# A change to a kernel

A Trainium2 kernel in raw Bass. Each change is traced through the code before it is run; then its result is given, and at the end why.

## The inputs

From the reference program:

~~~python
kernel_name = 'mk_dlrm_tower_d1_rec_r8_64daf3'
~~~

The reference program's inputs, by name, type and shape:

~~~text
r_dense_output: float32 [2048, 128]
ids: int32 [2048, 26]
tbl_0: float32 [12500, 128]
tbl_1: float32 [1250, 128]
tbl_2: float32 [125000, 128]
tbl_3: float32 [1000, 128]
tbl_4: float32 [12500, 128]
tbl_5: float32 [1000, 128]
tbl_6: float32 [1000, 128]
tbl_7: float32 [1000, 128]
tbl_8: float32 [1000, 128]
tbl_9: float32 [1250, 128]
tbl_10: float32 [1250, 128]
tbl_11: float32 [1000, 128]
tbl_12: float32 [12500, 128]
tbl_13: float32 [12500, 128]
tbl_14: float32 [1250, 128]
tbl_15: float32 [1000, 128]
tbl_16: float32 [12500, 128]
tbl_17: float32 [12500, 128]
tbl_18: float32 [1000, 128]
tbl_19: float32 [1250, 128]
tbl_20: float32 [1000, 128]
tbl_21: float32 [12500, 128]
tbl_22: float32 [1250, 128]
tbl_23: float32 [12500, 128]
tbl_24: float32 [1250, 128]
tbl_25: float32 [1250, 128]
W_top1: float32 [607, 512]
b_top1: float32 [512]
W_top2: float32 [512, 256]
b_top2: float32 [256]
W_top3: float32 [256, 1]
~~~

## The kernel

This version passes the check below.

~~~python
from contextlib import ExitStack
import concourse.bass as bass
import numpy as np
from concourse import mybir
P = 128
B, D = 2048, 128
TABLES = 26
SLOTS = TABLES + 1
TILES = B // P
BLOCK_TILES = 4
BLOCKS = TILES // BLOCK_TILES
BLOCK = BLOCK_TILES * P
PAIR = 2 * P
ONEHOT_TABLES = [3, 5, 6, 7, 8, 11]
GATHERED = [t for t in range(TABLES) if t not in ONEHOT_TABLES]
ONE, GATH = len(ONEHOT_TABLES), len(GATHERED)
SLOT_TABLES = GATHERED + ONEHOT_TABLES
VOCAB = 1000
CHUNKS = 8
CHUNK_ROWS = VOCAB // CHUNKS
HALF = CHUNKS // 2
HALVES = 2
ONEHOT_BUFFERS = 3
UNITS_OH = 2 * ONE
FILLS = UNITS_OH // 2
START_FILLS = ONE // 2 + 1
assert ONE == 6, "the order of the steps below counts on it"
BESIDE = [ONE - 2, ONE - 4]
TR_SLOTS = 1 + GATH
TR_GROUPS = [range(s, min(s + 4, TR_SLOTS)) for s in range(0, TR_SLOTS, 4)]
SHARE = 4
STRIDE = P // SHARE
SIDE = SLOTS - 1
ROWS = STRIDE * (SHARE - 1) + SIDE
QUADS = P // SHARE
GRAM_UNIT = 8
UNITS = QUADS // GRAM_UNIT
PAIRS = SLOTS * (SLOTS - 1) // 2
COLUMNS = -(-(PAIRS + 1) // 3) * 3
KP = COLUMNS // 3
H1, H2 = 512, 256
N1 = H1 // P
PARTS = {False: {1: (0, BLOCK_TILES)}, True: {0: (0, 2), 1: (2, 2)}}
PAIR_UNITS = 4
SPLIT_PRODUCTS = [(0, 0), (1, 0), (0, 1)]
BANKS = 3
def turns(last):
    single, double = [], []
    for h in range(2):
        v = h * ONE
        gathers = not (last and h == 1)
        single += [("slots", 2 * h, g) for g in range(len(TR_GROUPS))]
        single += [("onehot", v + x) for x in range(2) if gathers]
        single += [("slots", 2 * h + 1, g) for g in range(len(TR_GROUPS))]
        single += [("onehot", v + x) for x in range(2, ONE) if gathers]
        double += [("gram", t, u) for t in (2 * h, 2 * h + 1) for u in range(UNITS)]
        if h in PARTS[last]:
            first, tiles = PARTS[last][h]
            single += [("pairsT", first, k) for k in range(3)] + [("h2", first, m) for m in range(tiles // 2)]
            double += [("pairs", first, n) for n in range(PAIR_UNITS)] + [("h1", first, n) for n in range(2)]
    mailboxes = {f"bank{k}": single[k::BANKS] for k in range(BANKS)}
    return mailboxes | {f"banks{k}": double[k::2] for k in range(2)}
USES = {last: turns(last) for last in (False, True)}
MAILBOXES = list(USES[False])
MAILBOX_OF = {last: {use: m for m in MAILBOXES for use in USES[last][m]} for last in (False, True)}
START_USES = {m: len(range(int(m[-1]), ONE, BANKS)) if m.startswith("bank") and m[:5] != "banks" else 0
              for m in MAILBOXES}
def pair_base(g):
    return g * (g - 1) // 2
def unit_slots(n):
    slots = list(range(8 * n + 1, min(8 * n + 9, SLOTS)))
    half = len(slots) // 2
    return [(g, k if k < half else 4 + k - half) for k, g in enumerate(slots)]
def build(nc, dense, ids, ids_t, tables, w1, w2, b2, w3, y):
    f32, f32r, f16, i32 = mybir.dt.float32, mybir.dt.float32r, mybir.dt.float16, mybir.dt.int32
    ALU = mybir.AluOpType
    ACT = mybir.ActivationFunctionType
    dense_v = dense.rearrange("(p t) d -> p t d", t=TILES)
    ids_v = ids.rearrange("(p t) f -> p t f", t=TILES)
    ctx = ExitStack()
    with ctx:
        def sb(name, shape, dt=f32):
            return ctx.enter_context(nc.sbuf_tensor(name, shape, dt))
        def sem(name):
            return ctx.enter_context(nc.semaphore(name))
        emb = sb("emb", [P, BLOCK_TILES, TR_SLOTS, D])
        emb_t = sb("emb_t", [P, 2, P, STRIDE])
        staged = sb("staged", [P, 2, P, ONE])
        ids_sb = sb("ids_sb", [P, BLOCK_TILES, TABLES], i32)
        hi = sb("hi", [CHUNK_ROWS, ONE, CHUNKS, D], f32r)
        lo = sb("lo", [CHUNK_ROWS, ONE, CHUNKS, D], f32r)
        onehot = sb("onehot", [CHUNK_ROWS, ONEHOT_BUFFERS, HALF, PAIR], f32r)
        ids_f = sb("ids_f", [ONE, B], f16)
        pick = sb("pick", [ONE, ONE], f16)
        row_i = sb("row_i", [P, CHUNKS], i32)
        row_f = sb("row_f", [P, CHUNKS])
        ident = sb("ident", [P, P])
        gram = sb("gram", [P, BLOCK_TILES, QUADS, SIDE])
        pairs = sb("pairs", [P, SHARE, COLUMNS])
        top_in = sb("top_in", [P, 4, 2, BLOCK], f32r)
        w1_sb = [sb(f"w1_{part}", [P, 4, H1], f32r) for part in ("hi", "lo")]
        w2_sb = [sb(f"w2_{part}", [P, N1, H2], f32r) for part in ("hi", "lo")]
        w3_sb = sb("w3_sb", [P, H2])
        b2_sb = sb("b2_sb", [P, H2])
        h2 = sb("h2", [P, 2, H2])
        y_block = sb("y_block", [P, BLOCK_TILES])
        y_sb = sb("y_sb", [P, TILES])
        dense_in = [top_in[:, 0, a, :] for a in range(2)]
        pairs_in = [top_in[0:KP, 1:4, a, :] for a in range(2)]
        h1_in = [[top_in[:, k, a, :] for k in (1, 2, 0, 3)] for a in range(2)]
        emb_t_row = emb_t[:, :, :, :].rearrange("p a b c -> p (a b c)")
        raw = emb_t_row[0:CHUNK_ROWS, 0:ONE * CHUNKS * D].rearrange("p (k c d) -> p k c d", k=ONE, c=CHUNKS)
        ids_raw = emb_t_row[0:ONE, ONE * CHUNKS * D:ONE * CHUNKS * D + B].bitcast(i32)
        w2_raw = emb[:, 2, :, :].rearrange("p s d -> p (s d)")[:, 0:N1 * H2].rearrange("p (k n) -> p k n", k=N1)
        w1_raw = emb[:, 3, :, :].rearrange("p s d -> p (s d)")[:, 0:5 * H1].rearrange("p (k n) -> p k n", k=5)
        bank_ps = [ctx.enter_context(nc.psum_tensor(f"bank_ps{k}", [P, 4, P], f32)) for k in range(BANKS)]
        ids_ps = ctx.enter_context(nc.psum_tensor("ids_ps", [P, 2, PAIR], f32))
        gram_ps = [ctx.enter_context(nc.psum_tensor(f"gram_ps{k}", [P, GRAM_UNIT, P], f32)) for k in range(2)]
        ids_ready = [sem(f"ids_ready{i}") for i in range(BLOCK_TILES)]
        dense_ready = [sem(f"dense_ready{i}") for i in range(BLOCK_TILES)]
        gathered = [sem(f"gathered{i}") for i in range(BLOCK_TILES)]
        raw_ready = [sem(f"raw_ready{k}") for k in range(ONE)]
        ids_t_ready = sem("ids_t_ready")
        w1_ready = sem("w1_ready")
        w2_ready = sem("w2_ready")
        vectors_ready = sem("vectors_ready")
        hi_made = sem("hi_made")
        lo_made = sem("lo_made")
        ids_f_made = sem("ids_f_made")
        zeroed = sem("zeroed")
        consts_made = sem("consts_made")
        rows_made = sem("rows_made")
        pads_made = sem("pads_made")
        w1_summed = sem("w1_summed")
        w_hi_made = sem("w_hi_made")
        w_lo_made = sem("w_lo_made")
        dense_hi_made = sem("dense_hi_made")
        dense_lo_made = sem("dense_lo_made")
        pairs_hi_made = sem("pairs_hi_made")
        h1_hi_made = sem("h1_hi_made")
        ids_spread = sem("ids_spread")
        onehot_ready = sem("onehot_ready")
        onehot_used = sem("onehot_used")
        moved = sem("moved")
        h2_biased = sem("h2_biased")
        h2_folded = sem("h2_folded")
        y_ready = sem("y_ready")
        y_stored = sem("y_stored")
        gather_begun, spread_begun = sem("gather_begun"), sem("spread_begun")
        full = {m: sem(f"{m}_full") for m in MAILBOXES}
        taken = {m: sem(f"{m}_taken") for m in MAILBOXES}
        takers = {m: 2 if m.startswith("banks") else 1 for m in MAILBOXES}
        def wait_full(eng, at, use):
            b, last = at
            m = MAILBOX_OF[last][use]
            filled = [[x for x in USES[z][m] if x[0] != "onehot"] for z in (False, last)]
            eng.wait_ge(full[m], b * len(filled[0]) + (filled[1].index(use) + 1))
        def takes(at, use, more):
            b, last = at
            m = MAILBOX_OF[last][use]
            return b * (takers[m] * len(USES[False][m])) \
                + takers[m] * (START_USES[m] + USES[last][m].index(use) + more)
        def wait_empty(eng, at, use):
            eng.wait_ge(taken[MAILBOX_OF[at[1]][use]], takes(at, use, 1))
        def wait_taken(eng, at, use):
            eng.wait_ge(taken[MAILBOX_OF[at[1]][use]], takes(at, use, 2))
        def halves(at, v):
            return at[0] * (HALVES * UNITS_OH) + HALVES * (ONE + v)
        def bank(at, use):
            m = MAILBOX_OF[at[1]][use]
            return bank_ps[int(m[-1])], full[m], taken[m]
        def banks(at, use):
            m = MAILBOX_OF[at[1]][use]
            return gram_ps[int(m[-1])], full[m], taken[m]
        def row(ps):
            return ps.rearrange("n g c -> n (g c)")
        block = ctx.enter_context(nc.Block())
        def load_raw(eng, k):
            table = tables[ONEHOT_TABLES[k]].rearrange("(p c) d -> p c d", c=CHUNKS)
            for rows in (slice(0, 112), slice(112, CHUNK_ROWS)):
                eng.dma_start(raw[rows, k, :, :], table[rows, :, :]).then_inc(raw_ready[k], 16)
        @block.sync
        def _(sp):
            def load_tile(t, i):
                sp.dma_start(ids_sb[:, i:i + 1, :], ids_v[:, bass.ds(t, 1), :]).then_inc(ids_ready[i], 16)
                sp.dma_start(emb[:, i, 0:1, :], dense_v[:, bass.ds(t, 1), :]).then_inc(dense_ready[i], 16)
            load_tile(0, 0)
            for k in range(1, ONE, 2):
                load_raw(sp, k)
            load_tile(1, 1)
            sp.dma_start(w2_raw, w2.rearrange("(k p) n -> p k n", p=P)).then_inc(w2_ready, 16)
            sp.dma_start(w1_raw[:, 3, :], w1[0:D, :]).then_inc(w1_ready, 16)
            sp.dma_start(w1_raw[:, 4, :], w1[D + COLUMNS:D + COLUMNS + D, :]).then_inc(w1_ready, 16)
            sp.dma_start(w1_raw[0:KP, 0:3, :], w1[D:D + COLUMNS, :].rearrange("(k p) n -> p k n", p=KP))\
              .then_inc(w1_ready, 16)
            for i, parts in ((2, 1), (3, 3)):
                sp.wait_ge(w_hi_made, parts)
                sp.wait_ge(w_lo_made, parts)
                load_tile(i, i)
            with sp.Fori(1, BLOCKS) as b:
                for i in range(BLOCK_TILES):
                    wait_taken(sp, (b - 1, False), ("slots", i, len(TR_GROUPS) - 1))
                    load_tile(b * BLOCK_TILES + i, i)
            sp.wait_ge(y_ready, BLOCKS + 1)
            sp.dma_start(y.rearrange("(p t) o -> p (t o)", t=TILES), y_sb[:, :]).then_inc(y_stored, 16)
            sp.wait_ge(y_stored, 16)
        @block.gpsimd
        def _(pool):
            pool.memset(ident[:, :], 0.0).then_inc(zeroed, 1)
            pool.memset(pick[:, :], 0.0).then_inc(zeroed, 1)
            pool.iota(row_i[:, :], pattern=[[1, CHUNKS]], base=0, channel_multiplier=CHUNKS).then_inc(consts_made, 1)
            pool.wait_ge(zeroed, 2)
            pool.affine_select(out=ident[:, :], in_=ident[:, :], compare_op=ALU.not_equal, fill=1.0, base=0,
                               pattern=[[-1, P]], channel_multiplier=1).then_inc(consts_made, 1)
            pool.affine_select(out=pick[:, :], in_=pick[:, :], compare_op=ALU.not_equal, fill=1.0, base=0,
                               pattern=[[-1, ONE]], channel_multiplier=1).then_inc(consts_made, 1)
            with pool.Fori(0, BLOCKS) as b:
                for i in range(BLOCK_TILES):
                    pool.wait_ge(ids_ready[i], b * 16 + 16)
                    pool.sem_inc(gather_begun, 1)
                    for s, t in enumerate(GATHERED):
                        pool.indirect_dma_start(
                            emb[:, i, 1 + s, :], None, tables[t],
                            bass.IndirectOffsetOnAxis(ap=ids_sb[:, i, t:t + 1], axis=0),
                        ).then_inc(gathered[i], 16)
        @block.scalar
        def _(act):
            act.dma_start(ids_raw, ids_t).then_inc(ids_t_ready, 16)
            for k in range(0, ONE, 2):
                load_raw(act, k)
            act.dma_start(b2_sb[:, :], b2.rearrange("(a n) -> a n", a=1).to_broadcast([P, H2])).then_inc(vectors_ready, 16)
            act.dma_start(w3_sb[:, :], w3.rearrange("(a n) o -> a (n o)", a=1).to_broadcast([P, H2]))\
               .then_inc(vectors_ready, 16)
            for k in range(ONE):
                act.wait_ge(raw_ready[k], 32)
                act.activation(hi[:, k, :, :], raw[:, k, :, :], ACT.Copy).then_inc(hi_made, 1)
            def stage(ps, u, free):
                act.activation(staged[:, :, :, u], ps[:, 0:2, :], ACT.Copy).then_inc(free, 1)
            for u in range(ONE):
                act.wait_ge(onehot_used, HALVES * (u + 1))
                stage(bank_ps[u % BANKS], u, taken[f"bank{u % BANKS}"])
            act.wait_ge(w2_ready, 16)
            act.activation(w2_sb[0][:, :, :], w2_raw, ACT.Copy).then_inc(w_hi_made, 1)
            act.wait_ge(w1_ready, 3 * 16)
            act.activation(w1_sb[0][0:KP, 0:3, :], w1_raw[0:KP, 0:3, :], ACT.Copy).then_inc(w_hi_made, 1)
            act.wait_ge(w1_summed, 1)
            act.activation(w1_sb[0][:, 3, :], w1_raw[:, 3, :], ACT.Copy).then_inc(w_hi_made, 1)
            act.wait_ge(pads_made, 3)
            def run_block(at):
                def take_onehot(v):
                    ps, _, free = bank(at, ("onehot", v))
                    act.wait_ge(onehot_used, halves(at, v + 1))
                    stage(ps, v % ONE, free)
                def move_staged(i):
                    act.activation(emb_t[:, i % 2, :, TR_SLOTS:SLOTS], staged[:, i % 2, :, :], ACT.Copy)\
                       .then_inc(moved, 1)
                def take_slots(i):
                    for g, slots in enumerate(TR_GROUPS):
                        use = ("slots", i, g)
                        ps, _, free = bank(at, use)
                        wait_full(act, at, use)
                        if g == 0:
                            act.activation(dense_in[0][:, i * P:(i + 1) * P], ps[:, 0, :], ACT.Copy)\
                               .then_inc(dense_hi_made, 1)
                        n = len(slots)
                        act.activation(emb_t[:, i % 2, :, slots[0]:slots[0] + n],
                                       ps[:, 0:n, :].rearrange("d f p -> d p f"), ACT.Copy).then_inc(free, 1)
                def take_gram(i, u):
                    use = ("gram", i, u)
                    ps, _, free = banks(at, use)
                    wait_full(act, at, use)
                    for j in (0, 1):
                        last = act.activation(
                            gram[STRIDE * j:STRIDE * j + SIDE, i, u * GRAM_UNIT:(u + 1) * GRAM_UNIT, :],
                            ps[STRIDE * j:STRIDE * j + SIDE, :, j * SIDE:(j + 1) * SIDE], ACT.Copy)
                    last.then_inc(free, 1)
                def take_pairs(first, tiles):
                    lanes = tiles * QUADS
                    for n in range(PAIR_UNITS):
                        use = ("pairs", first, n)
                        ps, _, free = banks(at, use)
                        wait_full(act, at, use)
                        for g, place in (x for x in unit_slots(n) if x[1] < 4):
                            last = act.activation(
                                pairs[0:lanes, :, pair_base(g):pair_base(g + 1)],
                                ps[0:lanes, place, :].rearrange("q (j f) -> q j f", j=SHARE)[:, :, 0:g], ACT.Copy)
                        last.then_inc(free, 1)
                def split_first_in(first, tiles):
                    lanes = tiles * QUADS
                    for k in range(3):
                        use = ("pairsT", first, k)
                        ps, _, _ = bank(at, use)
                        wait_full(act, at, use)
                        act.activation(pairs_in[0][:, k, 0:tiles * P].rearrange("k (q j) -> k q j", j=SHARE),
                                       ps[0:KP, :, 0:lanes].rearrange("k j q -> k q j"), ACT.Copy)\
                           .then_inc(pairs_hi_made, 1)
                def first_relu(first, tiles):
                    for n in range(2):
                        use = ("h1", first, n)
                        ps, _, _ = banks(at, use)
                        wait_full(act, at, use)
                        for k in range(2):
                            act.activation(h1_in[0][2 * n + k][:, 0:tiles * P],
                                           row(ps[:, 4 * k:4 * k + 4, :])[:, 0:tiles * P], ACT.Relu)\
                               .then_inc(h1_hi_made, 1)
                for h in range(2):
                    i, v = 2 * h, h * ONE
                    more = not (at[1] and h == 1)
                    top = h in PARTS[at[1]]
                    take_slots(i)
                    wait_taken(act, at, ("slots", i, len(TR_GROUPS) - 1))
                    move_staged(i)
                    move_staged(i + 1)
                    if more:
                        act.wait_ge(moved, at[0] * BLOCK_TILES + (i + 2))
                        take_onehot(v)
                    take_gram(i, 0)
                    take_gram(i, 1)
                    if more:
                        take_onehot(v + 1)
                    take_gram(i, 2)
                    take_slots(i + 1)
                    take_gram(i, 3)
                    beside = BESIDE[h] if more else 0
                    for u in range(UNITS):
                        if u < beside:
                            take_onehot(v + 2 + u)
                        take_gram(i + 1, u)
                    if top and not at[1]:
                        take_onehot(v + ONE - 2)
                    if top:
                        take_pairs(*PARTS[at[1]][h])
                        if not at[1]:
                            take_onehot(v + ONE - 1)
                        split_first_in(*PARTS[at[1]][h])
                        first_relu(*PARTS[at[1]][h])
            with act.Fori(0, BLOCKS - 1) as b:
                run_block((b, False))
            run_block((BLOCKS - 1, True))
        @block.vector
        def _(dve):
            dve.wait_ge(ids_t_ready, 16)
            dve.tensor_copy(ids_f[:, :], ids_raw).then_inc(ids_f_made, 1)
            dve.wait_ge(ids_f_made, 1)
            dve.memset(gram[:, :, :, :], 0.0).then_inc(pads_made, 1)
            dve.wait_ge(consts_made, 3)
            dve.tensor_copy(row_f[:, :], row_i[:, :]).then_inc(rows_made, 1)
            dve.wait_ge(rows_made, 1)
            def make_onehot(k, s, n):
                dve.tensor_tensor(
                    onehot[:, n % ONEHOT_BUFFERS, :, :],
                    ids_ps[0:CHUNK_ROWS, k, :].unsqueeze(1).to_broadcast([CHUNK_ROWS, HALF, PAIR]),
                    row_f[0:CHUNK_ROWS, s * HALF:(s + 1) * HALF].unsqueeze(2)
                    .to_broadcast([CHUNK_ROWS, HALF, PAIR]),
                    ALU.is_equal).then_inc(onehot_ready, 1)
            for u in range(ONE):
                dve.wait_ge(hi_made, u + 1)
                dve.tensor_tensor(lo[:, u, :, :], raw[:, u, :, :], hi[:, u, :, :].bitcast(f32), ALU.subtract)\
                   .then_inc(lo_made, 1)
                dve.wait_ge(ids_spread, u // 2 + 1)
                for s in range(HALVES):
                    n = HALVES * u + s
                    if n >= ONEHOT_BUFFERS:
                        dve.wait_ge(onehot_used, n + 1 - ONEHOT_BUFFERS)
                    make_onehot(u % 2, s, n)
            dve.wait_ge(lo_made, ONE)
            dve.memset(emb_t[:, :, :, SLOTS:STRIDE], 0.0).then_inc(pads_made, 1)
            dve.memset(pairs[:, :, PAIRS:PAIRS + 1], 1.0)
            dve.memset(pairs[:, :, PAIRS + 1:COLUMNS], 0.0).then_inc(pads_made, 1)
            def next_onehot(at, v, s):
                if v >= (ONE if at[1] else UNITS_OH + 2):
                    return
                if v % 2 == 0 and s == 0:
                    dve.wait_ge(ids_spread, at[0] * FILLS + (START_FILLS + v // 2))
                dve.wait_ge(onehot_used, halves(at, v) + (s + 1 - ONEHOT_BUFFERS))
                make_onehot(v % 2, s, HALVES * (ONE + v) + s)
            next_onehot((0, False), 0, 0)
            next_onehot((0, False), 0, 1)
            next_onehot((0, False), 1, 0)
            dve.wait_ge(w_hi_made, 1)
            dve.tensor_tensor(w2_sb[1][:, :, :], w2_raw, w2_sb[0][:, :, :].bitcast(f32), ALU.subtract)\
               .then_inc(w_lo_made, 1)
            dve.wait_ge(w1_ready, 3 * 16)
            dve.tensor_tensor(w1_raw[:, 3, :], w1_raw[:, 3, :], w1_raw[:, 4, :], ALU.add).then_inc(w1_summed, 1)
            dve.wait_ge(w_hi_made, 2)
            dve.tensor_tensor(w1_sb[1][0:KP, 0:3, :], w1_raw[0:KP, 0:3, :], w1_sb[0][0:KP, 0:3, :].bitcast(f32),
                              ALU.subtract).then_inc(w_lo_made, 1)
            dve.wait_ge(w_hi_made, 3)
            dve.wait_ge(w1_summed, 1)
            dve.tensor_tensor(w1_sb[1][:, 3, :], w1_raw[:, 3, :], w1_sb[0][:, 3, :].bitcast(f32), ALU.subtract)\
               .then_inc(w_lo_made, 1)
            dve.wait_ge(vectors_ready, 2 * 16)
            def run_block(at):
                def take_gram(i, u):
                    use = ("gram", i, u)
                    ps, _, free = banks(at, use)
                    wait_full(dve, at, use)
                    for j in (2, 3):
                        last = dve.tensor_copy(
                            gram[STRIDE * j:STRIDE * j + SIDE, i, u * GRAM_UNIT:(u + 1) * GRAM_UNIT, :],
                            ps[STRIDE * j:STRIDE * j + SIDE, :, j * SIDE:(j + 1) * SIDE])
                    last.then_inc(free, 1)
                def split_dense(i):
                    dve.wait_ge(dense_hi_made, at[0] * BLOCK_TILES + (i + 1))
                    wait_taken(dve, at, ("slots", i, 0))
                    dve.tensor_tensor(dense_in[1][:, i * P:(i + 1) * P], emb_t[:, i % 2, :, 0],
                                      dense_in[0][:, i * P:(i + 1) * P].bitcast(f32), ALU.subtract)\
                       .then_inc(dense_lo_made, 1)
                def take_pairs(first, tiles):
                    lanes = tiles * QUADS
                    for n in range(PAIR_UNITS):
                        use = ("pairs", first, n)
                        ps, _, free = banks(at, use)
                        wait_full(dve, at, use)
                        for g, place in (x for x in unit_slots(n) if x[1] >= 4):
                            last = dve.tensor_copy(
                                pairs[0:lanes, :, pair_base(g):pair_base(g + 1)],
                                ps[0:lanes, place, :].rearrange("q (j f) -> q j f", j=SHARE)[:, :, 0:g])
                        last.then_inc(free, 1)
                def split_first_in(first, tiles):
                    lanes = tiles * QUADS
                    for k in range(3):
                        ps, _, free = bank(at, ("pairsT", first, k))
                        dve.wait_ge(pairs_hi_made, at[0] * 3 + (3 * (first // 2 if at[1] else 0) + k + 1))
                        hi_part, lo_part = (pairs_in[a][:, k, 0:tiles * P].rearrange("k (q j) -> k q j", j=SHARE)
                                            for a in range(2))
                        dve.tensor_tensor(lo_part, ps[0:KP, :, 0:lanes].rearrange("k j q -> k q j"),
                                          hi_part.bitcast(f32), ALU.subtract).then_inc(free, 1)
                def first_relu(first, tiles):
                    for n in range(2):
                        ps, _, free = banks(at, ("h1", first, n))
                        for k in range(2):
                            dve.wait_ge(h1_hi_made, at[0] * 4 + (4 * (first // 2 if at[1] else 0) + 2 * n + k + 1))
                            last = dve.scalar_tensor_tensor(
                                h1_in[1][2 * n + k][:, 0:tiles * P], row(ps[:, 4 * k:4 * k + 4, :])[:, 0:tiles * P],
                                0.0, h1_in[0][2 * n + k][:, 0:tiles * P].bitcast(f32), ALU.max, ALU.subtract)
                        last.then_inc(free, 2)
                def last_layers(first, tiles):
                    for m in range(tiles // 2):
                        use = ("h2", first, m)
                        ps, _, free = bank(at, use)
                        wait_full(dve, at, use)
                        dve.wait_ge(h2_folded, at[0] * BLOCK_TILES + (first + 2 * m + 1))
                        dve.tensor_tensor(h2[:, :, :], ps[:, :, :].rearrange("p (t a) c -> p t (a c)", t=2),
                                          b2_sb[:, :].unsqueeze(1).to_broadcast([P, 2, H2]), ALU.add).then_inc(free, 1)
                        wait_taken(dve, at, use)
                        for k in range(2):
                            tile = first + 2 * m + k
                            dve.scalar_tensor_tensor(h2[:, k, :], h2[:, k, :], 0.0, w3_sb[:, :], ALU.max, ALU.mult,
                                                     accum_out=y_block[:, tile:tile + 1]).then_inc(h2_folded, 1)
                    dve.wait_ge(h2_folded, at[0] * BLOCK_TILES + (first + tiles + 1))
                    dve.tensor_copy(y_sb[:, bass.ds(at[0] * BLOCK_TILES + first, tiles)],
                                    y_block[:, first:first + tiles]).then_inc(y_ready, 1)
                for h in range(2):
                    i, v = 2 * h, h * ONE
                    more = not (at[1] and h == 1)
                    top = h in PARTS[at[1]]
                    def make(*which):
                        for x, s in which:
                            if more:
                                next_onehot(at, v + x, s)
                    split_dense(i)
                    make((1, 1))
                    take_gram(i, 0)
                    make((2, 0))
                    take_gram(i, 1)
                    make((2, 1), (3, 0))
                    take_gram(i, 2)
                    split_dense(i + 1)
                    take_gram(i, 3)
                    make((3, 1))
                    take_gram(i + 1, 0)
                    make((4, 0), (4, 1))
                    if h == 0:
                        make((5, 0))
                        take_gram(i + 1, 1)
                        make((5, 1))
                        take_gram(i + 1, 2)
                        make((6, 0), (6, 1))
                        take_gram(i + 1, 3)
                        make((7, 0))
                    else:
                        take_gram(i + 1, 1)
                        make((5, 0))
                        take_gram(i + 1, 2)
                        take_gram(i + 1, 3)
                        make((5, 1))
                    if top:
                        part = PARTS[at[1]][h]
                        ordinary = not at[1]
                        take_pairs(*part)
                        if ordinary:
                            make((6, 0))
                        split_first_in(*part)
                        if ordinary:
                            make((6, 1), (7, 0))
                        first_relu(*part)
                        last_layers(*part)
            dve.sem_inc(h2_folded, 1)
            with dve.Fori(0, BLOCKS - 1) as b:
                run_block((b, False))
            run_block((BLOCKS - 1, True))
        @block.tensor
        def _(pe):
            for m in MAILBOXES:
                pe.sem_inc(taken[m], takers[m])
            pe.wait_ge(consts_made, 3)
            pe.wait_ge(ids_f_made, 1)
            def spread(k, table, pair):
                return pe.matmul(ids_ps[:, k, :], pick[:, table:table + 1].to_broadcast([ONE, P]), ids_f[:, bass.ds(pair * PAIR, PAIR)],
                                 start=True, stop=True)
            def multiply(ps, u, n):
                for s in range(HALVES):
                    for c in range(HALF):
                        for part in (hi, lo):
                            chunk = s * HALF + c
                            last = pe.matmul(row(ps[:, 0:2, :]), part[:, u, chunk, :],
                                             onehot[:, (n + s) % ONEHOT_BUFFERS, c, :],
                                             start=chunk == 0 and part is hi, stop=chunk == CHUNKS - 1 and part is lo)
                    last.then_inc(onehot_used, 1)
                    if s == 0:
                        yield
            for u in range(ONE):
                if u == 0:
                    spread(0, 0, 0)
                    spread(1, 1, 0).then_inc(ids_spread, 1)
                elif u % 2 and u + 1 < ONE:
                    pe.wait_ge(onehot_ready, HALVES * (u + 1))
                    for k in range(2):
                        if u + 1 + k < ONE:
                            last = spread(k, u + 1 + k, 0)
                    last.then_inc(ids_spread, 1)
                pe.wait_ge(lo_made, u + 1)
                pe.wait_ge(taken[f"bank{u % BANKS}"], u // BANKS + 1)
                pe.wait_ge(onehot_ready, HALVES * u + 1)
                for _ in multiply(bank_ps[u % BANKS], u, HALVES * u):
                    pe.wait_ge(onehot_ready, HALVES * u + 2)
            pe.wait_ge(onehot_ready, HALVES * ONE)
            spread(0, 0, 1)
            spread(1, 1, 1).then_inc(ids_spread, 1)
            pe.wait_ge(pads_made, 3)
            def run_block(at):
                b, is_last = at
                def next_ids(v):
                    pe.wait_ge(onehot_ready, halves(at, v))
                    pe.sem_inc(spread_begun, 1)
                    for k in range(2):
                        if not is_last or v + k < ONE:
                            last = spread(k, (v + k) % ONE, b * 2 + (1 + (v + k) // ONE))
                    last.then_inc(ids_spread, 1)
                def onehot_gather(v):
                    use = ("onehot", v)
                    wait_empty(pe, at, use)
                    pe.wait_ge(onehot_ready, halves(at, v) + 1)
                    for _ in multiply(bank(at, use)[0], v % ONE, HALVES * (ONE + v)):
                        pe.wait_ge(onehot_ready, halves(at, v) + 2)
                def transpose_tile(i):
                    pe.wait_ge(gathered[i], b * (16 * GATH) + 16 * GATH)
                    pe.wait_ge(dense_ready[i], b * 16 + 16)
                    for g, slots in enumerate(TR_GROUPS):
                        use = ("slots", i, g)
                        ps, ready, _ = bank(at, use)
                        wait_empty(pe, at, use)
                        for s in slots:
                            last = pe.transpose(ps[:, s - slots[0], :], emb[:, i, s, :], ident[:, :])
                        last.then_inc(ready, 1)
                def gram_products(i, u):
                    use = ("gram", i, u)
                    ps, ready, _ = banks(at, use)
                    if u == 0:
                        for g in range(len(TR_GROUPS))[-BANKS:]:
                            wait_taken(pe, at, ("slots", i, g))
                        pe.wait_ge(moved, b * BLOCK_TILES + i + 1)
                    wait_empty(pe, at, use)
                    for k in range(GRAM_UNIT):
                        first = (u * GRAM_UNIT + k) * SHARE
                        quad = emb_t[:, i % 2, first:first + SHARE, :]
                        last = pe.matmul(ps[0:ROWS, k, 0:SHARE * SIDE], quad.rearrange("d j f -> d (j f)")[:, 0:ROWS],
                                         quad[:, :, 1:SLOTS], start=True, stop=True)
                    last.then_inc(ready, 1)
                def turn_products(first, tiles):
                    for u in (UNITS - 2, UNITS - 1):
                        wait_taken(pe, at, ("gram", first + tiles - 1, u))
                    for n in range(PAIR_UNITS):
                        use = ("pairs", first, n)
                        ps, ready, _ = banks(at, use)
                        wait_empty(pe, at, use)
                        for g, place in unit_slots(n):
                            last = pe.transpose(
                                ps[0:tiles * QUADS, place, :],
                                gram[:, first:first + tiles, :, g - 1].rearrange("f t q -> f (t q)"), ident[:, :])
                        last.then_inc(ready, 1)
                def turn_pairs(first, tiles):
                    lanes = tiles * QUADS
                    for n in (PAIR_UNITS - 2, PAIR_UNITS - 1):
                        wait_taken(pe, at, ("pairs", first, n))
                    for k in range(3):
                        use = ("pairsT", first, k)
                        ps, ready, _ = bank(at, use)
                        wait_empty(pe, at, use)
                        for j in range(SHARE):
                            last = pe.transpose(ps[0:KP, j, 0:lanes], pairs[0:lanes, j, k * KP:(k + 1) * KP],
                                                ident[0:lanes, 0:lanes])
                        last.then_inc(ready, 1)
                def first_layer(first, tiles):
                    cols = tiles * P
                    out = [row(banks(at, ("h1", first, n // 2))[0][:, 4 * (n % 2):4 * (n % 2) + 4, :])[:, 0:cols]
                           for n in range(N1)]
                    pe.wait_ge(w_lo_made, 3)
                    pe.wait_ge(dense_lo_made, b * BLOCK_TILES + (first + tiles))
                    for n in range(N1):
                        for w, x in SPLIT_PRODUCTS:
                            pe.matmul(out[n], w1_sb[w][:, 3, n * P:(n + 1) * P], dense_in[x][:, first * P:first * P + cols],
                                      start=(w, x) == (0, 0), stop=False)
                    for k in range(3):
                        wait_taken(pe, at, ("pairsT", first, k))
                        for n in range(N1):
                            for w, x in SPLIT_PRODUCTS:
                                last = pe.matmul(out[n], w1_sb[w][0:KP, k, n * P:(n + 1) * P],
                                                 pairs_in[x][:, k, 0:cols],
                                                 start=False, stop=k == 2 and (w, x) == SPLIT_PRODUCTS[-1])
                            if k == 2 and n % 2:
                                last.then_inc(banks(at, ("h1", first, n // 2))[1], 1)
                def second_layer(first, tiles):
                    for m in range(tiles // 2):
                        wait_empty(pe, at, ("h2", first, m))
                    for t in range(2):
                        for half in range(2):
                            if t == 0:
                                wait_taken(pe, at, ("h1", first, half))
                            for m in range(tiles // 2):
                                ps, ready, _ = bank(at, ("h2", first, m))
                                s = (2 * m + t) * P
                                for k in (2 * half, 2 * half + 1):
                                    for w, x in SPLIT_PRODUCTS:
                                        last = pe.matmul(row(ps[:, 2 * t:2 * t + 2, :]), h1_in[x][k][:, s:s + P],
                                                         w2_sb[w][:, k, :], start=k == 0 and (w, x) == (0, 0),
                                                         stop=k == N1 - 1 and (w, x) == SPLIT_PRODUCTS[-1])
                                if t == 1 and half == 1:
                                    last.then_inc(ready, 1)
                for h in range(2):
                    i, v = 2 * h, h * ONE
                    more = not (is_last and h == 1)
                    top = h in PARTS[is_last]
                    transpose_tile(i)
                    if more:
                        onehot_gather(v)
                    gram_products(i, 0)
                    if more:
                        next_ids(v + 2)
                    gram_products(i, 1)
                    if more:
                        onehot_gather(v + 1)
                    gram_products(i, 2)
                    transpose_tile(i + 1)
                    gram_products(i, 3)
                    beside = BESIDE[h] if more else 0
                    for u in range(UNITS):
                        if u == 1 and more:
                            next_ids(v + 4)
                        if u == 3 and h == 0 and not is_last:
                            next_ids(v + 6)
                        if u < beside:
                            onehot_gather(v + 2 + u)
                        gram_products(i + 1, u)
                    if top and not is_last:
                        onehot_gather(v + ONE - 2)
                    if top:
                        turn_products(*PARTS[is_last][h])
                        if not is_last:
                            next_ids(UNITS_OH)
                            onehot_gather(v + ONE - 1)
                        turn_pairs(*PARTS[is_last][h])
                        first_layer(*PARTS[is_last][h])
                        second_layer(*PARTS[is_last][h])
            with pe.Fori(0, BLOCKS - 1) as b:
                run_block((b, False))
            run_block((BLOCKS - 1, True))
def kernel(**inputs):
    import concourse.bacc as bacc
    from concourse.bass_utils import run_bass_kernel_spmd
    nc = bacc.Bacc("TRN2", target_bir_lowering=False, num_devices=1)
    arrays = {}
    def give(name, a):
        a = np.ascontiguousarray(a)
        arrays[name] = a
        return nc.dram_tensor(name, a.shape, mybir.dt.from_np(a.dtype), kind="ExternalInput").ap()
    ids = np.asarray(inputs["ids"])
    w1 = np.asarray(inputs["W_top1"])
    slot_feature = [0] + [1 + t for t in SLOT_TABLES]
    order = []
    for g in range(1, SLOTS):
        for f in range(g):
            i, j = sorted((slot_feature[f], slot_feature[g]))
            order.append(D + i * SLOTS - i * (i + 1) // 2 + j - i - 1)
    w1 = np.concatenate([w1[:D], w1[order], np.asarray(inputs["b_top1"])[None],
                         np.zeros((COLUMNS - PAIRS - 1, H1), w1.dtype), w1[D + PAIRS:]])
    ids_t = ids[:, ONEHOT_TABLES].reshape(P, TILES, ONE).transpose(2, 1, 0).reshape(ONE, B)
    args = [give("dense", inputs["r_dense_output"]), give("ids", ids), give("ids_t", ids_t)]
    args.append([give(f"table{t}", inputs[f"tbl_{t}"]) for t in range(TABLES)])
    args += [give("w1", w1), give("w2", inputs["W_top2"]),
             give("b2", inputs["b_top2"]), give("w3", inputs["W_top3"])]
    y = nc.dram_tensor("y", (B, 1), mybir.dt.float32, kind="ExternalOutput").ap()
    build(nc, *args, y)
    r = run_bass_kernel_spmd(nc, [arrays], core_ids=[0])
    return r.results[0]["y"]
~~~

## The check

Each version is built for the chip and then run in the instruction-level simulator with its race detector on. The run must end, and the outputs must be finite and agree with the reference within bounds. A version can fail by a data race, a semaphore race, a deadlock, NaN or inf, wrong values, a read of memory that it has not written, or a refusal by the build. The simulator fills memory that was never written with NaN and refuses most reads of bytes that still belong to an earlier tile.

## Change 1, to the kernel above

~~~diff
--- before.py
+++ after.py
@@ -29,9 +29,9 @@
 TR_SLOTS = 1 + GATH
 TR_GROUPS = [range(s, min(s + 4, TR_SLOTS)) for s in range(0, TR_SLOTS, 4)]
 SHARE = 4
-STRIDE = P // SHARE
 SIDE = SLOTS - 1
-ROWS = STRIDE * (SHARE - 1) + SIDE
+ROWS = SLOTS * SHARE - 1
+COPIES = [(j, SLOTS * j // 64 * 64, SLOTS * j + SIDE) for j in reversed(range(SHARE))]
 QUADS = P // SHARE
 GRAM_UNIT = 8
 UNITS = QUADS // GRAM_UNIT
@@ -84,7 +84,7 @@
         def sem(name):
             return ctx.enter_context(nc.semaphore(name))
         emb = sb("emb", [P, BLOCK_TILES, TR_SLOTS, D])
-        emb_t = sb("emb_t", [P, 2, P, STRIDE])
+        emb_t = sb("emb_t", [P, 2, P, SLOTS])
         staged = sb("staged", [P, 2, P, ONE])
         ids_sb = sb("ids_sb", [P, BLOCK_TILES, TABLES], i32)
         hi = sb("hi", [CHUNK_ROWS, ONE, CHUNKS, D], f32r)
@@ -95,7 +95,7 @@
         row_i = sb("row_i", [P, CHUNKS], i32)
         row_f = sb("row_f", [P, CHUNKS])
         ident = sb("ident", [P, P])
-        gram = sb("gram", [P, BLOCK_TILES, QUADS, SIDE])
+        gram = sb("gram", [ROWS, BLOCK_TILES, QUADS, SIDE])
         pairs = sb("pairs", [P, SHARE, COLUMNS])
         top_in = sb("top_in", [P, 4, 2, BLOCK], f32r)
         w1_sb = [sb(f"w1_{part}", [P, 4, H1], f32r) for part in ("hi", "lo")]
@@ -110,7 +110,7 @@
         h1_in = [[top_in[:, k, a, :] for k in (1, 2, 0, 3)] for a in range(2)]
         emb_t_row = emb_t[:, :, :, :].rearrange("p a b c -> p (a b c)")
         raw = emb_t_row[0:CHUNK_ROWS, 0:ONE * CHUNKS * D].rearrange("p (k c d) -> p k c d", k=ONE, c=CHUNKS)
-        ids_raw = emb_t_row[0:ONE, ONE * CHUNKS * D:ONE * CHUNKS * D + B].bitcast(i32)
+        ids_raw = gram[0:ONE, :, :, :].bitcast(i32).rearrange("p t q g -> p (t q g)")[:, 0:B]
         w2_raw = emb[:, 2, :, :].rearrange("p s d -> p (s d)")[:, 0:N1 * H2].rearrange("p (k n) -> p k n", k=N1)
         w1_raw = emb[:, 3, :, :].rearrange("p s d -> p (s d)")[:, 0:5 * H1].rearrange("p (k n) -> p k n", k=5)
         bank_ps = [ctx.enter_context(nc.psum_tensor(f"bank_ps{k}", [P, 4, P], f32)) for k in range(BANKS)]
@@ -130,7 +130,7 @@
         zeroed = sem("zeroed")
         consts_made = sem("consts_made")
         rows_made = sem("rows_made")
-        pads_made = sem("pads_made")
+        columns_made = sem("columns_made")
         w1_summed = sem("w1_summed")
         w_hi_made = sem("w_hi_made")
         w_lo_made = sem("w_lo_made")
@@ -245,7 +245,7 @@
             act.activation(w1_sb[0][0:KP, 0:3, :], w1_raw[0:KP, 0:3, :], ACT.Copy).then_inc(w_hi_made, 1)
             act.wait_ge(w1_summed, 1)
             act.activation(w1_sb[0][:, 3, :], w1_raw[:, 3, :], ACT.Copy).then_inc(w_hi_made, 1)
-            act.wait_ge(pads_made, 3)
+            act.wait_ge(columns_made, 1)
             def run_block(at):
                 def take_onehot(v):
                     ps, _, free = bank(at, ("onehot", v))
@@ -269,10 +269,9 @@
                     use = ("gram", i, u)
                     ps, _, free = banks(at, use)
                     wait_full(act, at, use)
-                    for j in (0, 1):
-                        last = act.activation(
-                            gram[STRIDE * j:STRIDE * j + SIDE, i, u * GRAM_UNIT:(u + 1) * GRAM_UNIT, :],
-                            ps[STRIDE * j:STRIDE * j + SIDE, :, j * SIDE:(j + 1) * SIDE], ACT.Copy)
+                    for j, start, end in COPIES:
+                        last = act.activation(gram[start:end, i, u * GRAM_UNIT:u * GRAM_UNIT + GRAM_UNIT // 2, :],
+                                              ps[start:end, 0:GRAM_UNIT // 2, j * SIDE:(j + 1) * SIDE], ACT.Copy)
                     last.then_inc(free, 1)
                 def take_pairs(first, tiles):
                     lanes = tiles * QUADS
@@ -283,7 +282,7 @@
                         for g, place in (x for x in unit_slots(n) if x[1] < 4):
                             last = act.activation(
                                 pairs[0:lanes, :, pair_base(g):pair_base(g + 1)],
-                                ps[0:lanes, place, :].rearrange("q (j f) -> q j f", j=SHARE)[:, :, 0:g], ACT.Copy)
+                                ps[0:lanes, place, 0:SHARE * SLOTS].rearrange("q (j f) -> q j f", j=SHARE)[:, :, 0:g], ACT.Copy)
                         last.then_inc(free, 1)
                 def split_first_in(first, tiles):
                     lanes = tiles * QUADS
@@ -342,7 +341,6 @@
             dve.wait_ge(ids_t_ready, 16)
             dve.tensor_copy(ids_f[:, :], ids_raw).then_inc(ids_f_made, 1)
             dve.wait_ge(ids_f_made, 1)
-            dve.memset(gram[:, :, :, :], 0.0).then_inc(pads_made, 1)
             dve.wait_ge(consts_made, 3)
             dve.tensor_copy(row_f[:, :], row_i[:, :]).then_inc(rows_made, 1)
             dve.wait_ge(rows_made, 1)
@@ -364,9 +362,8 @@
                         dve.wait_ge(onehot_used, n + 1 - ONEHOT_BUFFERS)
                     make_onehot(u % 2, s, n)
             dve.wait_ge(lo_made, ONE)
-            dve.memset(emb_t[:, :, :, SLOTS:STRIDE], 0.0).then_inc(pads_made, 1)
             dve.memset(pairs[:, :, PAIRS:PAIRS + 1], 1.0)
-            dve.memset(pairs[:, :, PAIRS + 1:COLUMNS], 0.0).then_inc(pads_made, 1)
+            dve.memset(pairs[:, :, PAIRS + 1:COLUMNS], 0.0).then_inc(columns_made, 1)
             def next_onehot(at, v, s):
                 if v >= (ONE if at[1] else UNITS_OH + 2):
                     return
@@ -395,10 +392,9 @@
                     use = ("gram", i, u)
                     ps, _, free = banks(at, use)
                     wait_full(dve, at, use)
-                    for j in (2, 3):
-                        last = dve.tensor_copy(
-                            gram[STRIDE * j:STRIDE * j + SIDE, i, u * GRAM_UNIT:(u + 1) * GRAM_UNIT, :],
-                            ps[STRIDE * j:STRIDE * j + SIDE, :, j * SIDE:(j + 1) * SIDE])
+                    for j, start, end in COPIES:
+                        last = dve.tensor_copy(gram[start:end, i, u * GRAM_UNIT + GRAM_UNIT // 2:(u + 1) * GRAM_UNIT, :],
+                                               ps[start:end, GRAM_UNIT // 2:GRAM_UNIT, j * SIDE:(j + 1) * SIDE])
                     last.then_inc(free, 1)
                 def split_dense(i):
                     dve.wait_ge(dense_hi_made, at[0] * BLOCK_TILES + (i + 1))
@@ -415,7 +411,7 @@
                         for g, place in (x for x in unit_slots(n) if x[1] >= 4):
                             last = dve.tensor_copy(
                                 pairs[0:lanes, :, pair_base(g):pair_base(g + 1)],
-                                ps[0:lanes, place, :].rearrange("q (j f) -> q j f", j=SHARE)[:, :, 0:g])
+                                ps[0:lanes, place, 0:SHARE * SLOTS].rearrange("q (j f) -> q j f", j=SHARE)[:, :, 0:g])
                         last.then_inc(free, 1)
                 def split_first_in(first, tiles):
                     lanes = tiles * QUADS
@@ -538,7 +534,7 @@
             pe.wait_ge(onehot_ready, HALVES * ONE)
             spread(0, 0, 1)
             spread(1, 1, 1).then_inc(ids_spread, 1)
-            pe.wait_ge(pads_made, 3)
+            pe.wait_ge(columns_made, 1)
             def run_block(at):
                 b, is_last = at
                 def next_ids(v):
@@ -587,8 +583,9 @@
                         wait_empty(pe, at, use)
                         for g, place in unit_slots(n):
                             last = pe.transpose(
-                                ps[0:tiles * QUADS, place, :],
-                                gram[:, first:first + tiles, :, g - 1].rearrange("f t q -> f (t q)"), ident[:, :])
+                                ps[0:tiles * QUADS, place, 0:ROWS],
+                                gram[:, first:first + tiles, :, g - 1].rearrange("f t q -> f (t q)"),
+                                ident[0:ROWS, 0:ROWS])
                         last.then_inc(ready, 1)
                 def turn_pairs(first, tiles):
                     lanes = tiles * QUADS
~~~

### Trace

1. The hunks in the diff's order.
 - Constants: `STRIDE` (32) goes. `ROWS` becomes 27*4-1 = 107 (was 122). `COPIES` is new: (3,64,107), (2,0,80), (1,0,53), (0,0,26).
 - `emb_t` goes from [128,2,128,32] to [128,2,128,27], and `gram` from 128 to 107 partitions.
 - `ids_raw` moves from the tail of `emb_t` to `gram[0:6]`.
 - `pads_made` (target 3) becomes `columns_made` (target 1). The memsets of `gram` and of the `emb_t` pads go.
 - Both `take_gram` bodies change from two j values over 8 quads to four j values over 4 quads.
 - Both `take_pairs` bodies read columns 0:108 as (4,27).
 - `turn_products` transposes 107 rows with `ident[0:107,0:107]`.

2. Do the aliases fit? `emb_t` has 2*128*27 = 6912 words per partition and `raw` needs 6*8*128 = 6144, so it fits. `gram` has 4*32*26 = 3328 words and `ids_raw` takes 2048. The bitcast keeps 4 bytes, and t, q and g are contiguous, so the merge is one run. SBUF use falls.

3. Who orders the new life of `ids_raw`? The DMA raises `ids_t_ready` to 16, the Vector engine waits for it, copies into `ids_f`, raises `ids_f_made` and waits for it. The Vector engine's own `gram` writes come much later. ScalarE's `gram` writes wait on a bank filled by PE, and PE began with `pe.wait_ge(ids_f_made, 1)`. Both the DMA's write and the read precede every `gram` write.

4. Which waits left with the memsets? The `emb_t` memset followed `dve.wait_ge(lo_made, ONE)`, which stays. The increment of `columns_made` follows it, and ScalarE and PE wait for 1. So ScalarE's first `take_slots` write over `raw` still comes after all six subtracts that read `raw`. ScalarE's own reads, the `hi` copies, lie behind `hi_made`, for which the Vector engine waited. The first `pairs` memset has no increment, but the next one on the same FIFO engine carries it, with the same pairing as before.

5. Are any `emb_t` bytes unwritten without the pad memset? `take_slots` writes slots 0..20 and `move_staged` writes `TR_SLOTS:SLOTS` = 21..26. That makes 27 of 27. PE waits on the last three slot groups and on `moved` before the products.

6. Gram product, k = 0: `quad` is [128,4,27]. The stationary operand is the first 107 of 108 contiguous columns and the moving one is 4*26 = 104. The output is `ps[0:107, 0, 0:104]`. Row 27j+f, column 26j+(g-1) holds the product of slots f and g of sample j. Dropping row 107 loses only j=3, f=26, and f < g <= 26 never asks for it. Each k stays inside one bank: k = 0..3 in the first 2 KiB, 4..7 in the second.

7. Do ScalarE and VectorE now collide in PSUM? Formerly they read different quadrants of the same banks. Now ScalarE reads `0:GRAM_UNIT // 2`, the first bank, and VectorE reads the second, both over partitions 0..106. The Trainium skill on PSUM says that different banks can be accessed together, so no collision arises. The `gram` destinations are quads 8u..8u+3 and 8u+4..8u+7, disjoint between the engines.

8. The order of `COPIES`. j=3 writes rows 64..106 from columns 78..103. j=2 writes rows 0..79 from 52..77, j=1 rows 0..52 from 26..51, j=0 rows 0..25 from 0..25. The final owners are 0..25 j=0, 26..52 j=1, 53..79 j=2, 80..106 j=3. The rows needed are 0..25, 27..52, 54..79 and 81..106, and each has its right owner. Rows 26, 53 and 80 are f=26 and hold finite values of the wrong sample. All 107 rows are written, so the dropped `gram` memset leaves nothing unset. Starts at 64 with 43 partitions and at 0 with up to 80 stay within the array.

9. Overlapping writes: j=2 rewrites rows 64..79 of j=3, and j=1 and j=0 rewrite rows of j=2, with no semaphore between. Can an earlier copy land late? On VectorE, j=2's output starts in quadrant 0 after an output in quadrant 2, which the Trainium skill's rule for Vector instructions makes a held instruction. j=1 and j=0 have the same starts as j=2, so they are not held by that clause. For both engines the skill describes a strict FIFO queue. These copies have equal element counts and stream the same way, and none reads what another wrote. The skill's measured stale case is a read after a write; it does not say that two writes of one engine land in the wrong order.
 Would the race detector object? Some printed code waits on its own engine before rewriting bytes, such as `dve.wait_ge(h2_folded, ...)` before `h2` and `act.wait_ge(moved, ...)` before `staged`. Those guard rewrites of bytes with pending reads; neither is a pure write over write. This stays the open risk, not a proven fault.

10. Semaphore counts: each engine still raises `free` once per gram unit, on its last copy (j=0), and `takers` stays 2. `wait_taken` for units 2 and 3 of the last tile therefore still covers both engines' quads before `turn_products`.

11. Transposes: the input is `gram[107, tiles, 32, one column]`, merged to 128 columns (64 in the last block's parts). The identity is 107 by 107 and the output is `ps[0:128, place, 0:107]`. `take_pairs` views 108 columns as (4,27) and reads 0:g with g <= 26, so the highest column is 81+25 = 106. Column 107, which this transpose does not write, is never read. The bank split in `unit_slots` (places 0..3 ScalarE, 4..7 VectorE) is unchanged.

12. Last block: parts (0,2) and (2,2) read only tiles already copied. Next-block writes to `gram` follow products queued on PE after this block's transposes. No wait count depends on `STRIDE`, and no printed line still names it or `pads_made`.

13. Weighing: layout, aliases, banks and counts agree throughout. The riskiest access is the overlapping `gram[start:end, ...]` writes, closed by `reversed(range(SHARE))` on an in-order engine. If that does not satisfy the detector, a data race is the first failure. A pass is the more likely forecast.

Verdict before the run: it passes the check (chance of passing: 64 in 100).

### Result

The version failed with a data race.

~~~text
RaceCondition: Single-core race (core 0)
WRITE(gram) without proper synchronization with prior op WRITE(gram) which is DVE instruction #32, but this WRITE is only synchronized with DVE instructions through #27.
Prior Instruction I-1069 : DVE TensorCopy wait:S[banks0_full]>=R[DVE_tmp_1066] out=[dt.float32@gram_set+213096:[[3328, 43], [1, 104]]] in=[dt.float32@gram_ps0_set+66126:[[1024, 43], [128, 4], [1, 26]]] 
Current Instruction I-1070 : DVE TensorCopy out=[dt.float32@gram_set+104:[[3328, 80], [1, 104]]] in=[dt.float32@gram_ps0_set+564:[[1024, 80], [128, 4], [1, 26]]] 
~~~

## Trying a fix

Step 9 left this open. I-1069 is its j=3 write of 43 rows from 64, I-1070 its j=2 write of 80 rows from 0; neither waits between them. Every overlapping copy on both engines needs a wait on its predecessor's completion.

~~~diff
--- before.py
+++ after.py
@@ -132,4 +132,5 @@
         rows_made = sem("rows_made")
         columns_made = sem("columns_made")
+        act_laid, dve_laid = sem("act_laid"), sem("dve_laid")
         w1_summed = sem("w1_summed")
         w_hi_made = sem("w_hi_made")
@@ -270,7 +271,12 @@
                     ps, _, free = banks(at, use)
                     wait_full(act, at, use)
-                    for j, start, end in COPIES:
+                    for n, (j, start, end) in enumerate(COPIES):
+                        if n > 0:
+                            act.wait_ge(act_laid, at[0] * (BLOCK_TILES * UNITS * (SHARE - 1))
+                                        + ((i * UNITS + u) * (SHARE - 1) + n))
                         last = act.activation(gram[start:end, i, u * GRAM_UNIT:u * GRAM_UNIT + GRAM_UNIT // 2, :],
                                               ps[start:end, 0:GRAM_UNIT // 2, j * SIDE:(j + 1) * SIDE], ACT.Copy)
+                        if n < SHARE - 1:
+                            last.then_inc(act_laid, 1)
                     last.then_inc(free, 1)
                 def take_pairs(first, tiles):
@@ -393,7 +399,12 @@
                     ps, _, free = banks(at, use)
                     wait_full(dve, at, use)
-                    for j, start, end in COPIES:
+                    for n, (j, start, end) in enumerate(COPIES):
+                        if n > 0:
+                            dve.wait_ge(dve_laid, at[0] * (BLOCK_TILES * UNITS * (SHARE - 1))
+                                        + ((i * UNITS + u) * (SHARE - 1) + n))
                         last = dve.tensor_copy(gram[start:end, i, u * GRAM_UNIT + GRAM_UNIT // 2:(u + 1) * GRAM_UNIT, :],
                                                ps[start:end, GRAM_UNIT // 2:GRAM_UNIT, j * SIDE:(j + 1) * SIDE])
+                        if n < SHARE - 1:
+                            last.then_inc(dve_laid, 1)
                     last.then_inc(free, 1)
                 def split_dense(i):
~~~

Each engine now waits for its previous copy before rewriting shared rows. The first three copies of a unit raise its counter, 48 per block and 192 in all; the fourth still raises `free`. Both engines visit tiles and units in ascending order, so the targets match. Each wait counts only its own engine's earlier increments, so no cycle arises. The new risks are a miscount across blocks or a second, hidden race; both look small. Chance of passing: 88 in 100.

The patched version passed the check.

The pass shows that no race or deadlock remained and that the targets hold over all blocks; the patched version was not run on a chip. It cures the fault: each wait orders two writes that share rows. It gives up any overlap between successive copies of one unit on one engine. ScalarE's waits were not tested alone.

## Why change 1 failed

The rule comes from the message: to the race detector, the Vector engine's queue order does not order two overlapping writes. The message does not show this for ScalarE, and it is not a rule for TensorE: the accumulating matmuls of the passing kernel write the same PSUM bytes with no wait between them. Before the change each copy began at `STRIDE * j` with 26 rows, so no two copies of a unit shared a row. On a chip the harm is unclear: by the Trainium skill's model of held Vector instructions the j=2 copy starts after j=3 finishes, but j=1 and j=0 are not held.

The trace in hindsight. Step 9 found the exact rows, "j=2 rewrites rows 64..79 of j=3", with "no semaphore between", and then leaned on "a strict FIFO queue" and equal element counts, though it left an "open risk". Step 13 called the writes "closed by `reversed(range(SHARE))` on an in-order engine". That takes issue order for completion order. The Trainium skill's VectorE page says that the drain does not make even a same-engine read after write safe; step 9 set that case aside without a rule that orders two writes.

Its reading of the idioms was also incomplete. `dve.wait_ge(h2_folded, ...)` guards an earlier write of `h2` as well, since the fold writes `h2[:, k, :]`. A plain write over write stood in the passing kernel: the `gram` memset, ordered before the Vector copies through `pads_made`, PE and the bank's full semaphore.

Step 8's final owners hold only if the copies land in order. Step 9 also omits that j=0 rewrites rows of j=1. Step 13 did name a data race as the first failure to expect, but ranked it below a pass.

To carry over. When a change makes two writes of the Vector engine overlap in their bytes, look for a wait, or a chain of waits, that leads from the completion of the first to the second, or for an explicit drain between them; the race detector here does not accept queue order instead. Give overlapping ScalarE writes the same look, although this run does not show that case.
